# A change to a kernel

A Trainium2 kernel in raw Bass. Each change is traced through the code before it is run; then its result is given, and at the end why.

## The inputs

From the reference program:

~~~python
kernel_name = 'mk_flamingo_gated_d4_seqx_r4_ca3a4e'
~~~

The reference program's inputs, by name, type and shape:

~~~text
x: float32 [2, 1024, 256]
ctx_512: float32 [2, 64, 128]
g_xattn: float32 [4]
g_ffn: float32 [4]
L0_xattn_Wq: float32 [256, 1024]
L0_xattn_Wk: float32 [128, 1024]
L0_xattn_Wv: float32 [128, 1024]
L0_xattn_Wo: float32 [1024, 256]
L0_xattn_bo: float32 [256]
L0_ffn_Wr: float32 [256, 8]
L0_ffn_W1: float32 [8, 256, 1024]
L0_ffn_W2: float32 [8, 1024, 256]
L1_xattn_Wq: float32 [256, 256]
L1_xattn_bq: float32 [256]
L1_xattn_Wk: float32 [128, 256]
L1_xattn_bk: float32 [256]
L1_xattn_Wv: float32 [128, 256]
L1_xattn_bv: float32 [256]
L1_ffn_base_W: float32 [256, 256]
L1_ffn_base_b: float32 [256]
L1_ffn_disc_mu: float32 [8, 256]
L1_ffn_disc_sigma: float32 [8, 256]
L1_ffn_down_W: float32 [8, 256, 64]
L1_ffn_down_b: float32 [8, 64]
L1_ffn_up_W: float32 [8, 64, 256]
L1_ffn_up_b: float32 [8, 256]
L1_ffn_conv_W: float32 [8, 256, 256]
L1_ffn_conv_b: float32 [8, 256]
L2_xattn_Wq: float32 [256, 256]
L2_xattn_Wkv: float32 [512, 128]
L2_xattn_Wo: float32 [256, 256]
L2_ffn_U1: float32 [256, 64]
L2_ffn_V1: float32 [64, 1024]
L2_ffn_b1: float32 [1024]
L2_ffn_U2: float32 [1024, 64]
L2_ffn_V2: float32 [64, 256]
L2_ffn_b2: float32 [256]
L3_xattn_ln1_g: float32 [256]
L3_xattn_ln1_b: float32 [256]
L3_xattn_ln2_g: float32 [256]
L3_xattn_ln2_b: float32 [256]
L3_xattn_a1_wq: float32 [16, 256, 32]
L3_xattn_a1_wk: float32 [16, 256, 32]
L3_xattn_a1_wv: float32 [16, 256, 32]
L3_xattn_a1_li1_w: float32 [512, 256]
L3_xattn_a1_li1_b: float32 [256]
L3_xattn_a1_lnx_g: float32 [256]
L3_xattn_a1_lnx_b: float32 [256]
L3_xattn_a1_lny_g: float32 [256]
L3_xattn_a1_lny_b: float32 [256]
L3_xattn_a1_ln3_g: float32 [256]
L3_xattn_a1_ln3_b: float32 [256]
L3_xattn_a1_li2_w: float32 [256, 1024]
L3_xattn_a1_li2_b: float32 [1024]
L3_xattn_a1_li3_w: float32 [1024, 256]
L3_xattn_a1_li3_b: float32 [256]
L3_xattn_a2_wq: float32 [16, 256, 32]
L3_xattn_a2_wk: float32 [16, 128, 32]
L3_xattn_a2_wv: float32 [16, 128, 32]
L3_xattn_a2_li1_w: float32 [512, 256]
L3_xattn_a2_li1_b: float32 [256]
L3_xattn_a2_lnx_g: float32 [256]
L3_xattn_a2_lnx_b: float32 [256]
L3_xattn_a2_lny_g: float32 [128]
L3_xattn_a2_lny_b: float32 [128]
L3_xattn_a2_ln3_g: float32 [256]
L3_xattn_a2_ln3_b: float32 [256]
L3_xattn_a2_li2_w: float32 [256, 1024]
L3_xattn_a2_li2_b: float32 [1024]
L3_xattn_a2_li3_w: float32 [1024, 256]
L3_xattn_a2_li3_b: float32 [256]
L3_ffn_ln_gamma: float32 [256]
L3_ffn_ln_beta: float32 [256]
L3_ffn_router_w: float32 [256, 8]
L3_ffn_gate_up_w: float32 [8, 256, 2048]
L3_ffn_down_w: float32 [8, 1024, 256]
L3_ffn_shared_gate_up_w: float32 [256, 512]
L3_ffn_shared_down_w: float32 [256, 256]
~~~

## The kernel

This version passes the check below. Parts that the changes do not touch are left out, as marked.

~~~python
from contextlib import ExitStack
import concourse.bass as bass
from concourse import mybir
F32 = mybir.dt.float32
I32 = mybir.dt.int32
BF16 = mybir.dt.bfloat16
ALU = mybir.AluOpType
ACT = mybir.ActivationFunctionType
AX_X = mybir.AxisListType.X
P = 128
D = 256
DC = D // P
B = 2
T = 2048
TILES = T // P
PAIRS = TILES // 2
TOK = T // B
KEYS = 64
KD = 128
# ... lines 20 to 22 left out
PAIR = 2 * P
# ... lines 24 to 27 left out
def named_semaphores(nc, stage):
    taken = []
    def sem(name):
        taken.append(nc.alloc_semaphore(f"{stage}_{name}"))
        return taken[-1]
    def clear_semaphores():
        nc.clear_and_free_semaphores(taken)
        nc.all_engine_barrier()
    return sem, clear_semaphores
def make_core(nc, ctx):
    def sb(name, shape, dtype=F32):
        return ctx.enter_context(nc.sbuf_tensor(name, shape, dtype))
    return {
        "nc": nc,
        "x": sb("x_tokens", [P, TILES, D]),
        "xt": sb("x_features", [P, DC, T]),
        "xn": sb("xn_tokens", [P, TILES, D]),
        "ident": sb("ident", [P, P]),
        "gate_attn": sb("gate_attn", [P, 4]),
        "gate_ffn": sb("gate_ffn", [P, 4]),
        "ctx_t": sb("ctx_t", [P, B * KEYS]),
        "ctx_norm_t": sb("ctx_norm_t", [P, B * KEYS]),
        "areas": [sb(f"weights{n}", [P, words]) for n, words in enumerate(AREA_WORDS)],
        "ps": ctx.enter_context(nc.psum_tensor("banks", [P, 8, 512], F32)),
# ... lines 52 to 69 left out
def fetch(sp, plan):
    loads, weights_in, _, _ = plan
    for dst, src in loads:
        sp.dma_start(dst, src).then_inc(weights_in, 16)
def tiles_of(tensor):
    return lambda i: tensor[:, i, :]
def pair_of(tensor, j):
    return tensor[:, 2 * j:2 * j + 2, :].rearrange("p u d -> p (u d)")
def rows(ap, n=P):
    return ap.rearrange("(a n) -> a n", a=1).partition_broadcast(n)
def columns(ap):
    return ap.rearrange("(c p) -> p c", p=P)
def newton_root(eng, drain, var, v, t, y):
    eng.tensor_scalar(v, var, EPS, None, ALU.add)
    drain()
    eng.tensor_scalar(y.bitcast(I32), v.bitcast(I32), -0.5, NEWTON_SEED, ALU.mult, ALU.add)
    drain()
    for step in range(3):
        eng.tensor_tensor(t, y, y, ALU.mult)
        drain()
        eng.tensor_tensor(t, t, v, ALU.mult)
        drain()
        eng.tensor_scalar(t, t, -0.5, 1.5, ALU.mult, ALU.add)
        drain()
        last = eng.tensor_tensor(y, t, y, ALU.mult)
        if step < 2:
            drain()
    return last
def vector_root(nc, dve, var, h, t, y):
    nc.vector.tensor_scalar(t, var, EPS, None, ALU.add)
    nc.vector.tensor_scalar(h, var, EPS, -0.5, ALU.add, ALU.mult)
    dve.drain()
    nc.vector.tensor_scalar(y.bitcast(I32), t.bitcast(I32), -0.5, NEWTON_SEED, ALU.mult, ALU.add)
    dve.drain()
    for step in range(3):
        nc.vector.tensor_tensor(t, y, y, ALU.mult)
        dve.drain()
        nc.vector.tensor_tensor(t, t, h, ALU.mult)
        dve.drain()
        nc.vector.scalar_tensor_tensor(y, t, 1.5, y, ALU.add, ALU.mult)
        dve.drain()
def layer_norm(core, ctx, sem, name, on_vector=False):
    nc, ps = core["nc"], core["ps"]
    def sb(part, shape):
        return ctx.enter_context(nc.sbuf_tensor(f"{name}_{part}", shape, F32))
    stats = sb("stats", [P, 2, 2, 6])
    mv = sb("mv", [P, 2, 2, 2])
    rs = sb("rs", [P, 2, 2])
# ... lines 118 to 121 left out
    def measure(dve, j, src):
        p = j % 2
        for u in range(2):
            nc.vector.bn_stats(stats[:, p, u, :], src(2 * j + u))
        dve.drain()
        nc.vector.bn_aggr(mv[:, p, 0, :], stats[:, p, 0, :])
        last = nc.vector.bn_aggr(mv[:, p, 1, :], stats[:, p, 1, :])
        if on_vector:
            dve.drain()
            vector_root(nc, dve, mv[:, p, :, 1], v[:, :], t[:, :], rs[:, p, :])
        else:
            last.then_inc(measured, 1)
    def root(pool, j):
# ... lines 135 to 138 left out
        newton_root(nc.gpsimd, pool.drain, mv[:, j % 2, :, 1], v[:, :], t[:, :], rs[:, j % 2, :]).then_inc(rooted, 1)
    def normalise(dve, j, src, dst):
# ... lines 141 to 143 left out
        for u in range(2):
            last = nc.vector.tensor_scalar(dst(2 * j + u), src(2 * j + u), mv[:, p, u, 0:1],
                                           rs[:, p, u:u + 1], ALU.subtract, ALU.mult)
        last.then_inc(normalised, 1)
    def turn(pe, j, src, bank=7):
# ... lines 149 to 151 left out
        for c in range(DC):
            for u in range(2):
                last = nc.tensor.transpose(ps[:, bank, c * PAIR + u * P:c * PAIR + (u + 1) * P],
                                           src(2 * j + u)[:, c * P:(c + 1) * P], core["ident"][:, :])
        last.then_inc(turned, 1)
    def store(act, j, dsts, bank=7):
        act.wait_ge(turned, j + 1)
        for dst, gamma, beta in dsts:
            if gamma is None:
                last = nc.scalar.activation(dst[:, :, PAIR * j:PAIR * (j + 1)],
                                            ps[:, bank, :].rearrange("p (c n) -> p c n", c=DC), ACT.Copy)
            else:
                for c in range(DC):
                    last = nc.scalar.activation(
                        dst[:, c, PAIR * j:PAIR * (j + 1)], ps[:, bank, c * PAIR:(c + 1) * PAIR],
# ... lines 167 to 250 stand in the diff
    chunks = HEADS * width // P
    per = P // width
    with ExitStack() as ctx:
        def sb(part, shape):
            return ctx.enter_context(nc.sbuf_tensor(f"{name}_{part}", shape, F32))
        _, weights_in, weights_total, (finish, bias_row, gb) = plan
        wq_t, wo, turns, wk, wv = finish(sb)
        sem, clear_semaphores = named_semaphores(nc, name)
# ... lines 259 to 266 left out
        norm_measure, norm_root, norm_normalise, norm_turn, norm_store, norm_stored = layer_norm(core, ctx, sem, name + "_norm")
# ... lines 268 to 276 left out
        gamma, beta = (gb[:, 0, :], gb[:, 1, :]) if norm_out else (None, None)
        folds = []
        for c in range(chunks):
            for b in range(B):
                for dc in range(DC):
                    folds.append((c, wq_t[:, c, dc * P:(dc + 1) * P],
                                  blk[:, c % 2, 0, b].rearrange("p h k -> p (h k)"), per * KEYS,
                                  fold_q[:, b, dc, c * per * KEYS:(c + 1) * per * KEYS]))
                for m in range(per // 2):
# ... lines 286 to 297 stand in the diff
                                        pattern=[[-width, per]], channel_multiplier=1).then_inc(mask_set, 1)
                pool.wait_ge(mask_set, 2)
                nc.gpsimd.affine_select(out=mask[:, :], in_=mask[:, :], compare_op=ALU.is_ge, fill=0.0,
                                        base=width - 1, pattern=[[width, per]],
                                        channel_multiplier=-1).then_inc(mask_made, 1)
                if bias:
                    pool.wait_ge(bias_made, 1)
                for j in range(PAIRS):
                    if bias:
                        for u in range(2):
                            i = 2 * j + u
                            last = nc.gpsimd.tensor_tensor(out_tile(i), source(i), bias_row[:, :], ALU.add)
                        last.then_inc(bias_added, 1)
                    if j >= 1:
                        norm_root(pool, j - 1)
# ... lines 313 to 318 stand in the diff
                        pe.wait_ge(w_stored, n - 1)
                    for q, src in enumerate(srcs):
                        last = nc.tensor.transpose(ps[:, n % 2, q * P:(q + 1) * P], src, core["ident"][:, :])
                    last.then_inc(w_turned, 1)
                pe.wait_ge(w_stored, len(turns))
                def keys_values(c):
                    if c >= 2:
                        pe.wait_ge(kv_stored, c - 1)
                    nc.tensor.matmul(ps[:, c % 2, 0:P], wk[:, c * P:(c + 1) * P], context[:, :],
                                     start=True, stop=True)
                    nc.tensor.matmul(ps[:, c % 2, P:2 * P], wv[:, c * P:(c + 1) * P], context[:, :],
# ... lines 330 to 341 left out
                for i in range(TILES + 5):
                    if i < TILES:
# ... lines 344 to 346 left out
                        for h in range(2):
                            for dc in range(DC):
                                last = nc.tensor.matmul(ps[:, 2 * (i % 2) + h, :], core["xt"][:, dc, i * P:(i + 1) * P],
# ... lines 350 to 352 left out
                    if 1 <= i <= TILES:
# ... lines 354 to 357 left out
                        for c in range(HK // P):
                            last = nc.tensor.transpose(ps[:, 4 + c // 4, (c % 4) * P:(c % 4 + 1) * P],
                                                       ex[:, k % 2, 2 * c:2 * c + 2, :].rearrange("p h k -> p (h k)"),
                                                       core["ident"][:, :])
                        last.then_inc(probs_turned, 1)
                    if i >= 5 and i % 2 == 1:
                        norm_turn(pe, (i - 5) // 2, tiles_of(core["xn"]))
                    if 2 <= i <= TILES + 1:
# ... lines 366 to 369 left out
                        for c in range(HK // P):
                            last = nc.tensor.matmul(ps[:, 6, 0:D],
                                                    pt[:, k % 2, c * P:(c + 1) * P],
                                                    fold_v[:, k // (TILES // B), c, :],
                                                    start=(c == 0), stop=(c == HK // P - 1))
# ... lines 375 to 380 stand in the diff
                def store_kv(c):
                    act.wait_ge(kv_ready, c + 1)
                    nc.scalar.activation(kv[:, c].rearrange("p a b k -> p (a b k)"), ps[:, c % 2, 0:2 * P],
                                         ACT.Copy).then_inc(kv_stored, 1)
                store_kv(0)
                for n, (c, _, _, cols, dst) in enumerate(folds):
# ... lines 387 to 389 left out
                    nc.scalar.activation(dst, ps[:, 2 + n % 4, 0:cols], ACT.Copy).then_inc(fold_stored, 1)
                for i in range(TILES + 5):
                    if i < TILES:
                        act.wait_ge(centred, i + 1)
                        nc.scalar.activation(ex[:, i % 2], ex[:, i % 2], ACT.Exp, scale=scale).then_inc(exped, 1)
                    if 1 <= i <= TILES:
# ... lines 396 to 398 left out
                            act.wait_ge(out_ready, k - 1)
                        nc.scalar.activation(pt[:, k % 2, :], ps[:, 4:6, :].rearrange("p a n -> p (a n)"),
                                             ACT.Copy).then_inc(probs_stored, 1)
                    if i >= 5 and i % 2 == 1:
# ... lines 403 to 408 stand in the diff
                elif gate is None:
                    nc.vector.tensor_copy(bias_row[:, 0:1], bias_row[:, 0:1]).then_inc(bias_made, 1)
                else:
                    nc.vector.tensor_scalar(bias_row[:, :], bias_row[:, :], gate, None, ALU.mult).then_inc(bias_made, 1)
# ... lines 413 to 424 left out
                for i in range(TILES + 3):
# ... lines 426 to 435 left out
                    if i < TILES:
# ... lines 437 to 442 left out
                        nc.vector.tensor_tensor(ex[:, i % 2], scores,
                                                mx[:, i % 2, :].unsqueeze(2).to_broadcast([P, HEADS, KEYS]),
                                                ALU.subtract).then_inc(centred, 1)
                    if i >= 4 and i % 2 == 0:
                        norm_normalise(dve, (i - 4) // 2, out_tile, tiles_of(core["xn"]))
                    if 2 <= i <= TILES + 1:
                        k = i - 2
                        dve.wait_ge(out_ready, k + 1)
                        if bias:
# ... lines 452 to 458 left out
                        if k % 2 == 1:
                            dve.drain()
                            norm_measure(dve, k // 2, out_tile)
        clear_semaphores()
def attention_weights(a, layout, bias, norm_out):
    def make(carve):
        loads, finish = layout(carve)
        bias_row, gb = carve([P, D]), carve([P, 2, DC])
        if bias:
            loads = loads + [(bias_row[:, :], rows(a[bias]))]
        if norm_out:
            loads = loads + [(gb[:, k, :], columns(a[n])) for k, n in enumerate(norm_out)]
# ... lines 471 to 504 left out
def stage_experts(core, a, name, *, top, rows_tiles, capacity, plan, following, w1, w2, swiglu, gate,
                  norm_behind=True):
    nc, ps = core["nc"], core["ps"]
# ... lines 508 to 512 left out
    with ExitStack() as ctx:
        def sb(part, shape, dtype=F32):
            return ctx.enter_context(nc.sbuf_tensor(f"{name}_{part}", shape, dtype))
        sem, clear_semaphores = named_semaphores(nc, name)
# ... lines 517 to 529 left out
        if norm_behind:
            norm_measure, norm_root, norm_normalise, norm_turn, norm_store, norm_stored = layer_norm(core, ctx, sem, name + "_norm", on_vector=True)
# ... lines 532 to 563 left out
        _, weights_in, weights_total, (wr, gb, s1, s2) = plan
# ... lines 565 to 577 left out
        with nc.Block() as block:
# ... lines 579 to 626 left out
            def _(pool):
# ... lines 628 to 635 left out
                nc.gpsimd.affine_select(out=tri[:, :], in_=tri[:, :], compare_op=ALU.is_gt, fill=0.0, base=0,
                                        pattern=[[1, P]], channel_multiplier=-1).then_inc(made, 1)
# ... lines 638 to 669 left out
                        last = nc.tensor.matmul(ps[:, 0, i * E:(i + 1) * E], core["xt"][:, dc, i * P:(i + 1) * P],
                                                wr[:, dc, :], start=(dc == 0), stop=(dc == DC - 1))
# ... lines 672 to 762 left out
                        norm_turn(pe, j, tiles_of(core["xn"]))
            @block.scalar
            def _(act):
# ... lines 766 to 772 left out
                def store_rows(jj, p):
# ... lines 774 to 777 left out
                    if affine:
                        for c in range(DC):
                            last = nc.scalar.activation(xrt[:, p, c, :], ps[:, 7, c * PAIR:(c + 1) * PAIR], ACT.Identity,
                                                        bias=gb[:, 1, c:c + 1], scale=gb[:, 0, c:c + 1])
# ... lines 782 to 824 left out
            def _(dve):
# ... lines 826 to 835 left out
                tt(pr[:, :, :], logits, over_experts(col[:, 0, :]), ALU.subtract).then_inc(shifted, 1)
# ... lines 837 to 983 left out
        clear_semaphores()
# ... lines 985 to 994 left out
def stage_one_head(core, a, plan, following):
    nc, ps = core["nc"], core["ps"]
    gate = core["gate_attn"][:, 1:2]
    BK = B * KEYS
    with ExitStack() as ctx:
        _, weights_in, weights_total, (wq, wq_t, wk, wv, bq, bk, bv) = plan
        def sb(part, shape):
            return ctx.enter_context(nc.sbuf_tensor(f"l1a_{part}", shape, F32))
        sem, clear_semaphores = named_semaphores(nc, "l1a")
# ... lines 1004 to 1009 left out
        norm_measure, norm_root, norm_normalise, norm_turn, norm_store, norm_stored = layer_norm(core, ctx, sem, "l1a_norm", on_vector=True)
# ... lines 1011 to 1019 left out
        with nc.Block() as block:
            @block.sync
            def _(sp):
                fetch(sp, following)
            @block.gpsimd
            def _(pool):
                nc.gpsimd.memset(ex[:, :, :, :, :], 0.0).then_inc(zeroed, 1)
            @block.tensor
            def _(pe):
# ... lines 1029 to 1035 left out
                    nc.tensor.matmul(ps[:, 1, ec * BK:(ec + 1) * BK], wk[:, ec * P:(ec + 1) * P], core["ctx_t"][:, :],
                                     start=True, stop=True)
                nc.tensor.matmul(ps[:, 2, 0:D], core["ctx_t"][:, :], wv[:, :], start=True, stop=True).then_inc(kv_ready, 1)
# ... lines 1039 to 1073 left out
                        norm_turn(pe, j - 3, tiles_of(core["xn"]))
# ... lines 1075 to 1084 left out
            def _(act):
# ... lines 1086 to 1088 left out
                for ec in range(DC):
                    last = nc.scalar.activation(keys_t[:, ec, :], ps[:, 1, ec * BK:(ec + 1) * BK], ACT.Identity,
                                                bias=bk[:, ec:ec + 1])
# ... lines 1092 to 1108 left out
            def _(dve):
# ... lines 1110 to 1115 left out
                for j in range(PAIRS + 3):
# ... lines 1117 to 1125 left out
                    if j < PAIRS:
# ... lines 1127 to 1136 left out
                        nc.vector.tensor_tensor(own(j), own(j), mx[:, j % 2, :].unsqueeze(2).to_broadcast([P, 2, KEYS]),
                                                ALU.subtract).then_inc(centred, 1)
# ... lines 1139 to 1147 left out
        clear_semaphores()
# ... lines 1149 to 1151 left out
        base = carve([P, DC, D])
# ... lines 1153 to 1161 left out
def stage_adapter(core, a, plan, following):
    nc, ps = core["nc"], core["ps"]
    gate = core["gate_ffn"][:, 1:2]
    R = 64
    with ExitStack() as ctx:
        _, weights_in, weights_total, (base, base_row, mu, sigma, down_b, up_b, conv_b) = plan
        def sb(part, shape, dtype=F32):
            return ctx.enter_context(nc.sbuf_tensor(f"l1f_{part}", shape, dtype))
        sem, clear_semaphores = named_semaphores(nc, "l1f")
# ... lines 1171 to 1177 left out
        norm_measure, norm_root, norm_normalise, norm_turn, norm_store, norm_stored = layer_norm(core, ctx, sem, "l1f_norm", on_vector=True)
# ... lines 1179 to 1229 left out
        with nc.Block() as block:
            @block.sync
            def _(sp):
                fetch(sp, following)
# ... lines 1234 to 1276 left out
                    last = nc.tensor.transpose(ps[0:E, 2, b * P:(b + 1) * P], hot[:, b, :], core["ident"][:, :])
# ... lines 1278 to 1309 left out
                                nc.tensor.matmul(out, core["xt"][:, dc, i * P:(i + 1) * P], base_t[:, dc, :],
                                                 start=(dc == 0), stop=False)
# ... lines 1312 to 1315 left out
                        norm_turn(pe, j - 3, tiles_of(core["xn"]))
            @block.scalar
            def _(act):
# ... lines 1319 to 1323 left out
                nc.scalar.activation(junk[:, 0:1], core["xt"][:, 0, 0:1], ACT.Copy).then_inc(squares_made, 1)
# ... lines 1325 to 1337 left out
                for j in range(PAIRS + 3):
                    if j < PAIRS:
# ... lines 1340 to 1342 left out
                        nc.scalar.activation(ht[:, j % 2, :], ps[:, 2 + j % 2, 0:PAIR], ACT.Relu,
                                             bias=down_col[:, j // (PAIRS // B):j // (PAIRS // B) + 1]).then_inc(hid_stored, 1)
# ... lines 1345 to 1405 left out
        clear_semaphores()
# ... lines 1407 to 1431 left out
def stage_low_rank(core, a, plan, following):
    nc, ps = core["nc"], core["ps"]
    gate = core["gate_ffn"][:, 2:3]
    R = 64
    with ExitStack() as ctx:
        _, weights_in, weights_total, (u1, v1, u2, v2, b1, b2) = plan
        def sb(part, shape):
            return ctx.enter_context(nc.sbuf_tensor(f"l2f_{part}", shape, F32))
        sem, clear_semaphores = named_semaphores(nc, "l2f")
# ... lines 1441 to 1443 left out
        norm_measure, norm_root, norm_normalise, norm_turn, norm_store, norm_stored = layer_norm(core, ctx, sem, "l2f_norm", on_vector=True)
# ... lines 1445 to 1447 left out
        with nc.Block() as block:
            @block.sync
            def _(sp):
                fetch(sp, following)
            @block.gpsimd
            def _(pool):
                for n, padding in enumerate((u1[:, :, R:P], v1[R:P, :], u2[:, :, R:P], v2[R:P, :])):
                    if n >= 1:
                        pool.wait_ge(zeroed, n)
                    nc.gpsimd.memset(padding, 0.0).then_inc(zeroed, 1)
                pool.wait_ge(zeroed, 4)
                pool.wait_ge(bias_made, 1)
                for j in range(PAIRS):
                    for u in range(2):
                        i = 2 * j + u
                        last = nc.gpsimd.tensor_tensor(core["x"][:, i, :], core["x"][:, i, :], b2[:, :], ALU.add)
                    last.then_inc(bias_added, 1)
# ... lines 1465 to 1472 left out
                        last = nc.tensor.matmul(ps[:, 6 + j % 2, 0:PAIR], u1[:, dc, :], core["xt"][:, dc, PAIR * j:PAIR * (j + 1)],
                                                start=(dc == 0), stop=(dc == DC - 1))
# ... lines 1475 to 1508 left out
            def _(act):
# ... lines 1510 to 1516 left out
                for j in range(PAIRS + 1):
                    if j + 1 < PAIRS:
                        store_p(j + 1)
                    if j < PAIRS:
                        for f in range(FC):
# ... lines 1522 to 1525 left out
                            nc.scalar.activation(ht[:, j % 2, f, :], ps[:, n % 4, 0:PAIR], ACT.Gelu_apprx_tanh,
                                                 bias=b1[:, f:f + 1]).then_inc(hid_stored, 1)
# ... lines 1528 to 1534 left out
            def _(dve):
                dve.wait_ge(weights_in, weights_total)
                nc.vector.tensor_scalar(b2[:, :], b2[:, :], gate, None, ALU.mult).then_inc(bias_made, 1)
                for j in range(PAIRS):
                    dve.wait_ge(out_ready, j + 1)
                    dve.wait_ge(bias_added, j + 1)
                    x2 = pair_of(core["x"], j)
                    nc.vector.scalar_tensor_tensor(x2, ps[:, 5, :], gate, x2, ALU.mult, ALU.add).then_inc(out_added, 1)
                    dve.drain()
                    norm_measure(dve, j, tiles_of(core["x"]))
                    norm_normalise(dve, j, tiles_of(core["x"]), tiles_of(core["xn"]))
        clear_semaphores()
# ... lines 1547 to 1553 left out
        return nc.dram_tensor(name, shape, dtype, kind="Internal").ap()
# ... lines 1555 to 1571 left out
def stage_self_project(core, a, x1, scratch, plan, following):
    nc, ps = core["nc"], core["ps"]
    q_k_parts, v_scratch, out_scratch = scratch
    HD = L3_HEADS * L3_WIDTH
    BANKS = HD // PAIR
    with ExitStack() as ctx:
        _, weights_in, weights_total, (wq, wk, wv, ln1, gb) = plan
        def sb(part, shape, dtype=F32):
            return ctx.enter_context(nc.sbuf_tensor(f"l3p_{part}", shape, dtype))
        sem, clear_semaphores = named_semaphores(nc, "l3p")
# ... lines 1582 to 1585 left out
        norm1_measure, norm1_root, norm1_normalise, norm1_turn, norm1_store, norm1_stored = layer_norm(core, ctx, sem, "l3p_norm1", on_vector=True)
        norm2_measure, norm2_root, norm2_normalise, norm2_turn, norm2_store, norm2_stored = layer_norm(core, ctx, sem, "l3p_norm2", on_vector=True)
# ... lines 1588 to 1591 left out
        with nc.Block() as block:
# ... lines 1593 to 1625 left out
                        norm2_turn(pe, j, tiles_of(core["xn"]))
# ... lines 1627 to 1649 left out
            def _(act):
                act.wait_ge(weights_in, weights_total)
                def high(k, m):
# ... lines 1653 to 1656 left out
                    nc.scalar.activation(parts[:, k % 2, 0, m, :], ps[:, m, :], ACT.Copy,
                                         scale=L3_WIDTH ** -0.5 if m < BANKS else 1.0).then_inc(high_made, 1)
# ... lines 1659 to 1675 left out
            def _(dve):
                def remainder(k, m):
                    n = 2 * BANKS * k + m
                    dve.wait_ge(high_made, n + 1)
                    nc.vector.scalar_tensor_tensor(rest[:, m, :], ps[:, m, :], L3_WIDTH ** -0.5 if m < BANKS else 1.0,
                                                   parts[:, k % 2, 0, m, :], ALU.mult, ALU.subtract).then_inc(rest_made, 1)
                def low(k, m):
                    dve.wait_ge(mid_made, 2 * BANKS * k + m + 1)
                    nc.vector.tensor_tensor(parts[:, k % 2, 2, m, :], rest[:, m, :], parts[:, k % 2, 1, m, :],
                                            ALU.subtract).then_inc(low_made, 1)
                dve.wait_ge(weights_in, weights_total)
                def both_norms(j):
                    norm1_measure(dve, j, tiles_of(core["xn"]))
                    norm1_normalise(dve, j, tiles_of(core["xn"]), tiles_of(x1))
                    affine_rows(nc, dve, x1[:, 2 * j:2 * j + 2, :], ln1)
                    norm2_measure(dve, j, tiles_of(x1))
                    norm2_normalise(dve, j, tiles_of(x1), tiles_of(core["xn"]))
# ... lines 1693 to 1702 left out
        clear_semaphores()
# ... lines 1704 to 1708 left out
def stage_self_attention(core, scratch, following):
    nc, ps = core["nc"], core["ps"]
# ... lines 1711 to 1733 left out
    with ExitStack() as ctx:
        def sb(part, shape, dtype=F32):
            return ctx.enter_context(nc.sbuf_tensor(f"l3s_{part}", shape, dtype))
# ... lines 1737 to 1755 left out
        with nc.Fori(0, ENTRIES // 2) as jj:
            sem, clear_semaphores = named_semaphores(nc, "l3s")
# ... lines 1758 to 1761 left out
            with nc.Block() as block:
                @block.sync
                def _(sp):
                    load(sp, 2 * jj + 1, 1)
                    sp.wait_ge(out_ready, KC)
                    load(sp, 2 * jj + 2, 0)
                    for p in range(2):
                        sp.wait_ge(out_stored, KC * (p + 1))
                        sp.dma_start(out_scratch[bass.ds(2 * jj + p, 1)].rearrange("a p n -> p (a n)"),
                                     heads_out[:, p, :]).then_inc(out_sent, 16)
                    sp.wait_ge(out_sent, 32)
                @block.gpsimd
                def _(pool):
                    for v in range(2 * UNITS):
                        si = tile_of(v)
                        pool.wait_ge(inverted, v + 1)
                        nc.gpsimd.tensor_tensor(ex[v % RING][:, si * P:], ex[v % RING][:, si * P:],
                                                sm[:, v % RING:v % RING + 1].to_broadcast([P, TOK - si * P]), ALU.mult)
                        pool.drain()
                        nc.gpsimd.affine_select(out=ex[v % RING][:, si * P:(si + 1) * P], in_=ex[v % RING][:, si * P:(si + 1) * P],
                                                compare_op=ALU.is_gt, fill=0.0, base=0, pattern=[[1, P]],
                                                channel_multiplier=-1).then_inc(masked, 1)
# ... lines 1784 to 1840 left out
                def store_turned(eng, op, v, side):
# ... lines 1842 to 1844 left out
                    for g, (u, c0, size) in enumerate(groups):
# ... lines 1846 to 1853 left out
                        if side == 0:
                            last = op.activation(dst, src, ACT.Copy)
# ... lines 1856 to 1859 left out
                def _(act):
                    for v in range(2 * UNITS + OUT):
                        if v >= STORE:
                            store_turned(act, nc.scalar, v - STORE, 0)
                        if v < 2 * UNITS:
                            act.wait_ge(measured, v + 1)
                            if v >= RING:
                                act.wait_ge(turned, BANKFULS * ((v - RING) // UNITS) + groups_through((v - RING) % UNITS))
                            nc.scalar.activation(ex[v % RING][:, :], ps[:, 2 * (v % 2):2 * (v % 2) + 2, :].rearrange("p a n -> p (a n)"),
                                                 ACT.Exp, bias=mx[:, v % RING:v % RING + 1],
                                                 accum_out=sm[:, v % RING:v % RING + 1]).then_inc(exped, 1)
                        if v >= OUT and (v - OUT) % R == R - 1:
                            w = (v - OUT) // R
                            act.wait_ge(out_ready, w + 1)
                            si = ORDER[w % KC]
                            copy_bank(nc, heads_out[:, w // KC, si * P:(si + 1) * P],
                                      ps[:, 6 + w % 2, 0:P]).then_inc(out_stored, 1)
                @block.vector
                def _(dve):
                    for v in range(2 * UNITS + OUT):
                        if v < 2 * UNITS:
                            dve.wait_ge(scores_ready, v + 1)
                            nc.vector.tensor_reduce(mx[:, v % RING:v % RING + 1],
                                                    ps[:, 2 * (v % 2):2 * (v % 2) + 2, :].rearrange("p a n -> p (a n)"),
                                                    AX_X, ALU.max, negate=True).then_inc(measured, 1)
                        if v >= STORE:
                            store_turned(dve, nc.vector, v - STORE, 1)
                        if 1 <= v <= 2 * UNITS:
                            dve.wait_ge(exped, v)
                            nc.vector.reciprocal(sm[:, (v - 1) % RING:(v - 1) % RING + 1],
                                                 sm[:, (v - 1) % RING:(v - 1) % RING + 1]).then_inc(inverted, 1)
            clear_semaphores()
# ... lines 1892 to 1894 left out
def self_out_weights(a):
    def make(carve):
# ... lines 1897 to 1899 left out
        loads = [(w[:, :, :], a["L3_xattn_a1_li1_w"].rearrange("(g p) n -> p g n", p=P)),
                 (bias_row[:, :], rows(a["L3_xattn_a1_li1_b"])),
                 (gb[:, 0, :], columns(a["L3_xattn_a1_ln3_g"])), (gb[:, 1, :], columns(a["L3_xattn_a1_ln3_b"]))]
        return loads, (w, bias_row, gb)
    return make
def stage_self_out(core, a, x1, xo, scratch, plan, following):
    nc, ps = core["nc"], core["ps"]
    q_k_parts, v_scratch, out_scratch = scratch
    G = GROUPS
    with ExitStack() as ctx:
        _, weights_in, weights_total, (w, bias_row, gb) = plan
        def sb(part, shape):
            return ctx.enter_context(nc.sbuf_tensor(f"l3o_{part}", shape, F32))
        sem, clear_semaphores = named_semaphores(nc, "l3o")
        bias_added, out_ready, out_added = sem("bias_added"), sem("out_ready"), sem("out_added")
        heads_in = [sem(f"heads_in{j}") for j in range(PAIRS)]
        norm_measure, norm_root, norm_normalise, norm_turn, norm_store, norm_stored = layer_norm(core, ctx, sem, "l3o_norm", on_vector=True)
        heads = sb("heads", [P, 4, G, PAIR])
        def xo_tile(i):
            return xo[:, i, :]
# ... lines 1920 to 1932 stand in the diff
                for j in range(PAIRS):
                    for u in range(2):
                        last = nc.gpsimd.tensor_tensor(xo_tile(2 * j + u), x1[:, 2 * j + u, :], bias_row[:, :], ALU.add)
                    last.then_inc(bias_added, 1)
            @block.tensor
            def _(pe):
                pe.wait_ge(weights_in, weights_total)
                for j in range(PAIRS + 2):
                    if j < PAIRS:
                        pe.wait_ge(heads_in[j], 16)
                        if j >= 2:
                            pe.wait_ge(out_added, j - 1)
                        for u in range(2):
                            for g in range(G):
                                last = nc.tensor.matmul(ps[:, j % 2, u * D:(u + 1) * D], heads[:, j % 4, g, u * P:(u + 1) * P],
                                                        w[:, g, :], start=(g == 0), stop=(g == G - 1))
                        last.then_inc(out_ready, 1)
                    if j >= 2:
                        norm_turn(pe, j - 2, tiles_of(core["xn"]))
            @block.scalar
            def _(act):
                act.wait_ge(weights_in, weights_total)
                for j in range(PAIRS):
                    norm_store(act, j, [(core["xt"], gb[:, 0, :], gb[:, 1, :])])
            @block.vector
            def _(dve):
                for j in range(PAIRS):
                    dve.wait_ge(out_ready, j + 1)
                    dve.wait_ge(bias_added, j + 1)
                    x2 = pair_of(xo, j)
                    nc.vector.tensor_tensor(x2, ps[:, j % 2, :], x2, ALU.add).then_inc(out_added, 1)
                    dve.drain()
                    norm_measure(dve, j, xo_tile)
                    norm_normalise(dve, j, xo_tile, tiles_of(core["xn"]))
        clear_semaphores()
def mlp_weights(a, pfx, second):
    def make(carve):
# ... lines 1970 to 1972 left out
        loads = [(w2[:, :, :], a[pfx + "li2_w"].rearrange("(c p) n -> p c n", p=P)), (b2[:, :], columns(a[pfx + "li2_b"])),
                 (w3[:, :, :], a[pfx + "li3_w"].rearrange("(c p) n -> p c n", p=P)), (b3[:, :], rows(a[pfx + "li3_b"]))]
        if second:
            loads += [(gb[:, k, :], columns(a["L3_ffn_" + n])) for k, n in enumerate(("ln_gamma", "ln_beta"))]
        else:
            ln2 = carve([P, 2, D])
            loads += [(gb[:, k, :], columns(a["L3_xattn_a2_lnx_" + n])) for k, n in enumerate("gb")]
            loads += [(ln2[:, k, :], rows(a["L3_xattn_ln2_" + n])) for k, n in enumerate("gb")]
        return loads, (w2, b2, w3, b3, gb, ln2)
    return make
def stage_mlp(core, x1, xo, second, plan, following):
    nc, ps = core["nc"], core["ps"]
    name = "l3m2" if second else "l3m1"
    gate = core["gate_attn"][:, 3:4]
    with ExitStack() as ctx:
        _, weights_in, weights_total, (w2, b2, w3, b3, gb, ln2) = plan
        def sb(part, shape):
            return ctx.enter_context(nc.sbuf_tensor(f"{name}_{part}", shape, F32))
        sem, clear_semaphores = named_semaphores(nc, name)
        summed, hid_ready, hid_stored = sem("summed"), sem("hid_ready"), sem("hid_stored")
        out_ready, out_added = sem("out_ready"), sem("out_added")
        norm1_measure, norm1_root, norm1_normalise, norm1_turn, norm1_store, norm1_stored = layer_norm(core, ctx, sem, name + "_norm1", on_vector=True)
        norm2_measure, norm2_root, norm2_normalise, norm2_turn, norm2_store, norm2_stored = layer_norm(core, ctx, sem, name + "_norm2", on_vector=True)
# ... lines 1996 to 1998 left out
        whole, middle = (tiles_of(core["x"]), tiles_of(core["xn"])) if second else (x1_tile, x1_tile)
        with nc.Block() as block:
            @block.sync
            def _(sp):
                fetch(sp, following)
            @block.gpsimd
            def _(pool):
                pool.wait_ge(weights_in, weights_total)
                for j in range(PAIRS):
                    for u in range(2):
                        i = 2 * j + u
                        nc.gpsimd.tensor_tensor(xo[:, i, :], xo[:, i, :], x1[:, i, :], ALU.add)
                    pool.drain()
                    for u in range(2):
                        i = 2 * j + u
                        last = nc.gpsimd.tensor_tensor(xo[:, i, :], xo[:, i, :], b3[:, :], ALU.add)
                    last.then_inc(summed, 1)
# ... lines 2016 to 2030 left out
                        norm2_turn(pe, j - 3, tiles_of(core["xn"]))
# ... lines 2032 to 2042 left out
            def _(act):
                act.wait_ge(weights_in, weights_total)
                for j in range(PAIRS + 3):
                    if j < PAIRS:
                        for f in range(FC):
                            n = FC * j + f
                            act.wait_ge(hid_ready, n + 1)
                            if f == 0 and j >= 2:
                                act.wait_ge(out_ready, j - 1)
                            nc.scalar.activation(ht[:, j % 2, f, :], ps[:, n % 4, 0:PAIR], ACT.Gelu,
                                                 bias=b2[:, f:f + 1]).then_inc(hid_stored, 1)
                    if j >= 3:
                        norm2_store(act, j - 3, [(core["xt"], gb[:, 0, :], gb[:, 1, :])])
            @block.vector
            def _(dve):
                dve.wait_ge(weights_in, weights_total)
                for j in range(PAIRS):
# ... lines 2060 to 2077 left out
                    norm2_normalise(dve, j, middle, tiles_of(core["xn"]))
        clear_semaphores()
# ... lines 2080 to 2094 left out
def layer_3(core, a, plans):
    nc = core["nc"]
    scratch = self_attention_scratch(nc)
    with ExitStack() as ctx:
        x1 = ctx.enter_context(nc.sbuf_tensor("l3_x1", [P, TILES, D], F32))
        stage_self_project(core, a, x1, scratch, plans["l3p"], None)
        stage_self_attention(core, scratch, plans["l3o"])
        xo = ctx.enter_context(nc.sbuf_tensor("l3_xo", [P, TILES, D], F32))
        stage_self_out(core, a, x1, xo, scratch, plans["l3o"], plans["l3m1"])
        stage_mlp(core, x1, xo, False, plans["l3m1"], plans["l3a"])
        stage_attention(core, a, "l3a", 32, 32 ** -0.5, plans["l3a"], plans["l3m2"], tiles_of(x1), tiles_of(xo),
                        None, True, True, core["ctx_norm_t"])
        stage_mlp(core, x1, xo, True, plans["l3m2"], plans["l3f"])
    stage_experts(core, a, "l3f", top=2, rows_tiles=TOP2_TILES, capacity=None, plan=plans["l3f"], following=None,
                  w1="L3_ffn_gate_up_w", w2="L3_ffn_down_w", swiglu=True, gate=core["gate_ffn"][:, 3:4],
                  norm_behind=False)
def build_program(nc, a, out):
    a = dict(a, out=out)
    with ExitStack() as ctx:
        ctx.enter_context(nc.allow_non_contiguous_dma(reason="vectors of up to 1024 values, one per partition"))
        core = make_core(nc, ctx)
# ... lines 2116 to 2127 left out
                                   ("L3_ffn_shared_gate_up_w", "L3_ffn_shared_down_w")),
        }
        plans = {name: plan_weights(core, n % 2, name, make) for n, (name, make) in enumerate(makes.items())}
        with ExitStack() as first_ctx:
            def carve(shape):
# ... lines 2133 to 2141 stand in the diff
        stage_adapter(core, a, plans["l1f"], plans["l2a"])
        stage_attention(core, a, "l2a", 16, 16 ** -0.5, plans["l2a"], plans["l2f"], tiles_of(core["x"]), tiles_of(core["x"]),
                        core["gate_attn"][:, 2:3], None, None, core["ctx_t"])
        stage_low_rank(core, a, plans["l2f"], plans["l3p"])
        layer_3(core, a, plans)
_INS = ['x', 'ctx_512', 'g_xattn', 'g_ffn', 'L0_xattn_Wq', 'L0_xattn_Wk', 'L0_xattn_Wv', 'L0_xattn_Wo', 'L0_xattn_bo',
# ... lines 2148 to 2156 left out
        'L3_xattn_a2_lnx_b', 'L3_xattn_a2_lny_g', 'L3_xattn_a2_lny_b', 'L3_xattn_a2_ln3_g', 'L3_xattn_a2_ln3_b',
# ... lines 2158 to 2160 left out
def kernel(**inputs):
# ... lines 2162 to 2167 left out
    for name in _INS:
        array = _np.ascontiguousarray(inputs[name])
        arrays[f"in_{name}_dram"] = array
        args[name] = nc.dram_tensor(f"in_{name}_dram", array.shape, _mybir.dt.from_np(array.dtype),
# ... lines 2172 to 2176 left out
~~~

## The check

Each version is built for the chip and then run in the instruction-level simulator with its race detector on. The run must end, and the outputs must be finite and agree with the reference within bounds. A version can fail by a data race, a semaphore race, a deadlock, NaN or inf, wrong values, a read of memory that it has not written, or a refusal by the build. The simulator fills memory that was never written with NaN and refuses most reads of bytes that still belong to an earlier tile.

## Change 1, to the kernel above

~~~diff
--- before.py
+++ after.py
@@ -167,84 +167,86 @@
                         ACT.Identity, bias=beta[:, c:c + 1], scale=gamma[:, c:c + 1])
         last.then_inc(stored, 1)
     return measure, root, normalise, turn, store, stored
-def stage_start(core, a, following):
+def opening(core, a, ctx, sem):
     nc, ps = core["nc"], core["ps"]
-    with ExitStack() as ctx:
-        def sb(name, shape):
-            return ctx.enter_context(nc.sbuf_tensor(name, shape, F32))
-        sem, clear_semaphores = named_semaphores(nc, "start")
-        x_in, small_in = [sem(f"x_in{j}") for j in range(PAIRS)], sem("small_in")
-        ident_zero, ident_made = sem("ident_zero"), sem("ident_made")
-        ctx_measured, ctx_rooted, ctx_normalised = sem("ctx_measured"), sem("ctx_rooted"), sem("ctx_normalised")
-        ctx_turned = sem("ctx_turned")
-        norm_measure, norm_root, norm_normalise, norm_turn, norm_store, norm_stored = layer_norm(core, ctx, sem, "norm")
-        c_in = sb("c_in", [P, KD])
-        c_norm = sb("c_norm", [P, KD])
-        c_stats, c_mv, c_small = sb("c_stats", [P, 6]), sb("c_mv", [P, 2]), sb("c_small", [P, 3])
-        c_gb = sb("c_gb", [P, 2])
-        g_in = sb("g_in", [P, 8])
-        with nc.Block() as block:
-            @block.sync
-            def _(sp):
-                for j in range(PAIRS):
-                    sp.dma_start(core["x"][:, 2 * j:2 * j + 2, :],
-                                 a["x"].rearrange("b (t p) d -> p (b t) d", p=P)[:, 2 * j:2 * j + 2, :]).then_inc(x_in[j], 16)
-                fetch(sp, following)
-            @block.scalar
-            def _(act):
-                act.dma_start(c_in[:, :], a["ctx_512"].rearrange("b k d -> (b k) d")).then_inc(small_in, 16)
-                act.dma_start(g_in[:, 0:4], rows(a["g_xattn"])).then_inc(small_in, 16)
-                act.dma_start(g_in[:, 4:8], rows(a["g_ffn"])).then_inc(small_in, 16)
-                act.dma_start(c_gb[:, 0:1], columns(a["L3_xattn_a2_lny_g"])).then_inc(small_in, 16)
-                act.dma_start(c_gb[:, 1:2], columns(a["L3_xattn_a2_lny_b"])).then_inc(small_in, 16)
-                act.wait_ge(small_in, 80)
-                nc.scalar.activation(core["gate_attn"][:, :], g_in[:, 0:4], ACT.Tanh)
-                nc.scalar.activation(core["gate_ffn"][:, :], g_in[:, 4:8], ACT.Tanh)
-                act.wait_ge(ctx_turned, 2)
-                nc.scalar.activation(core["ctx_t"][:, :], ps[:, 0, 0:P], ACT.Copy)
-                nc.scalar.activation(core["ctx_norm_t"][:, :], ps[:, 1, 0:P], ACT.Identity,
-                                     bias=c_gb[:, 1:2], scale=c_gb[:, 0:1])
-                for j in range(PAIRS):
-                    norm_store(act, j, [(core["xt"], None, None)])
-            @block.gpsimd
-            def _(pool):
-                nc.gpsimd.memset(core["ident"][:, :], 0.0).then_inc(ident_zero, 1)
-                pool.wait_ge(ident_zero, 1)
-                nc.gpsimd.affine_select(out=core["ident"][:, :], in_=core["ident"][:, :], compare_op=ALU.not_equal,
-                                        fill=1.0, base=0, pattern=[[-1, P]],
-                                        channel_multiplier=1).then_inc(ident_made, 1)
-                pool.wait_ge(ctx_measured, 1)
-                newton_root(nc.gpsimd, pool.drain, c_mv[:, 1:2], c_small[:, 0:1], c_small[:, 1:2],
-                            c_small[:, 2:3]).then_inc(ctx_rooted, 1)
-                for j in range(PAIRS):
-                    norm_root(pool, j)
-            @block.vector
-            def _(dve):
-                dve.wait_ge(small_in, 80)
-                nc.vector.bn_stats(c_stats[:, :], c_in[:, :])
-                dve.drain()
-                nc.vector.bn_aggr(c_mv[:, :], c_stats[:, :]).then_inc(ctx_measured, 1)
-                dve.wait_ge(ctx_rooted, 1)
-                nc.vector.tensor_scalar(c_norm[:, :], c_in[:, :], c_mv[:, 0:1], c_small[:, 2:3],
-                                        ALU.subtract, ALU.mult).then_inc(ctx_normalised, 1)
-                for j in range(PAIRS + 1):
-                    if j < PAIRS:
-                        dve.wait_ge(x_in[j], 16)
-                        norm_measure(dve, j, tiles_of(core["x"]))
-                    if j >= 1:
-                        norm_normalise(dve, j - 1, tiles_of(core["x"]), tiles_of(core["xn"]))
-            @block.tensor
-            def _(pe):
-                pe.wait_ge(ident_made, 1)
-                pe.wait_ge(small_in, 80)
-                nc.tensor.transpose(ps[:, 0, 0:P], c_in[:, :], core["ident"][:, :]).then_inc(ctx_turned, 1)
-                pe.wait_ge(ctx_normalised, 1)
-                nc.tensor.transpose(ps[:, 1, 0:P], c_norm[:, :], core["ident"][:, :]).then_inc(ctx_turned, 1)
-                for j in range(PAIRS):
-                    norm_turn(pe, j, tiles_of(core["xn"]))
-        clear_semaphores()
+    def sb(name, shape):
+        return ctx.enter_context(nc.sbuf_tensor(f"open_{name}", shape, F32))
+    x_in, small_in = [sem(f"x_in{j}") for j in range(PAIRS)], sem("small_in")
+    ident_zero, ident_made = sem("ident_zero"), sem("ident_made")
+    ctx_normalised, ctx_turned, ctx_stored = sem("ctx_normalised"), sem("ctx_turned"), sem("ctx_stored")
+    x_normalised, x_turned, x_stored = sem("x_normalised"), sem("x_turned"), sem("x_stored")
+    c_in, c_norm = sb("c_in", [P, KD]), sb("c_norm", [P, KD])
+    c_stats, c_mv, c_small = sb("c_stats", [P, 6]), sb("c_mv", [P, 2]), sb("c_small", [P, 3])
+    c_gb, g_in = sb("c_gb", [P, 2]), sb("g_in", [P, 8])
+    stats, mv = sb("stats", [P, TILES, 6]), sb("mv", [P, TILES, 2])
+    h, t, rs = sb("h", [P, TILES]), sb("t", [P, TILES]), sb("rs", [P, TILES])
+    def sync(sp):
+        for j in range(PAIRS):
+            sp.dma_start(core["x"][:, 2 * j:2 * j + 2, :],
+                         a["x"].rearrange("b (t p) d -> p (b t) d", p=P)[:, 2 * j:2 * j + 2, :]).then_inc(x_in[j], 16)
+    def scalar(act):
+        act.dma_start(c_in[:, :], a["ctx_512"].rearrange("b k d -> (b k) d")).then_inc(small_in, 16)
+        act.dma_start(g_in[:, 0:4], rows(a["g_xattn"])).then_inc(small_in, 16)
+        act.dma_start(g_in[:, 4:8], rows(a["g_ffn"])).then_inc(small_in, 16)
+        act.dma_start(c_gb[:, 0:1], columns(a["L3_xattn_a2_lny_g"])).then_inc(small_in, 16)
+        act.dma_start(c_gb[:, 1:2], columns(a["L3_xattn_a2_lny_b"])).then_inc(small_in, 16)
+        act.wait_ge(small_in, 80)
+        nc.scalar.activation(core["gate_attn"][:, :], g_in[:, 0:4], ACT.Tanh)
+        nc.scalar.activation(core["gate_ffn"][:, :], g_in[:, 4:8], ACT.Tanh)
+        act.wait_ge(ctx_turned, 2)
+        nc.scalar.activation(core["ctx_t"][:, :], ps[:, 0, 0:P], ACT.Copy)
+        nc.scalar.activation(core["ctx_norm_t"][:, :], ps[:, 1, 0:P], ACT.Identity,
+                             bias=c_gb[:, 1:2], scale=c_gb[:, 0:1]).then_inc(ctx_stored, 1)
+        for j in range(PAIRS):
+            act.wait_ge(x_turned, j + 1)
+            nc.scalar.activation(core["xt"][:, :, PAIR * j:PAIR * (j + 1)],
+                                 ps[:, 6 + j % 2, :].rearrange("p (c n) -> p c n", c=DC), ACT.Copy).then_inc(x_stored, 1)
+    def gpsimd(pool):
+        nc.gpsimd.memset(core["ident"][:, :], 0.0).then_inc(ident_zero, 1)
+        pool.wait_ge(ident_zero, 1)
+        nc.gpsimd.affine_select(out=core["ident"][:, :], in_=core["ident"][:, :], compare_op=ALU.not_equal,
+                                fill=1.0, base=0, pattern=[[-1, P]], channel_multiplier=1).then_inc(ident_made, 1)
+    def vector(dve):
+        dve.wait_ge(small_in, 80)
+        nc.vector.bn_stats(c_stats[:, :], c_in[:, :])
+        dve.drain()
+        nc.vector.bn_aggr(c_mv[:, :], c_stats[:, :])
+        dve.drain()
+        vector_root(nc, dve, c_mv[:, 1:2], c_small[:, 0:1], c_small[:, 1:2], c_small[:, 2:3])
+        nc.vector.tensor_scalar(c_norm[:, :], c_in[:, :], c_mv[:, 0:1], c_small[:, 2:3],
+                                ALU.subtract, ALU.mult).then_inc(ctx_normalised, 1)
+        for i in range(TILES):
+            if i % 2 == 0:
+                dve.wait_ge(x_in[i // 2], 16)
+            nc.vector.bn_stats(stats[:, i, :], core["x"][:, i, :])
+        dve.drain()
+        for i in range(TILES):
+            nc.vector.bn_aggr(mv[:, i, :], stats[:, i, :])
+        dve.drain()
+        vector_root(nc, dve, mv[:, :, 1], h[:, :], t[:, :], rs[:, :])
+        for i in range(TILES):
+            nc.vector.tensor_scalar(core["xn"][:, i, :], core["x"][:, i, :], mv[:, i, 0:1], rs[:, i:i + 1],
+                                    ALU.subtract, ALU.mult).then_inc(x_normalised, 1)
+    def tensor(pe):
+        pe.wait_ge(ident_made, 1)
+        pe.wait_ge(small_in, 80)
+        nc.tensor.transpose(ps[:, 0, 0:P], c_in[:, :], core["ident"][:, :]).then_inc(ctx_turned, 1)
+        pe.wait_ge(ctx_normalised, 1)
+        nc.tensor.transpose(ps[:, 1, 0:P], c_norm[:, :], core["ident"][:, :]).then_inc(ctx_turned, 1)
+        for j in range(PAIRS):
+            pe.wait_ge(x_normalised, 2 * j + 2)
+            if j >= 2:
+                pe.wait_ge(x_stored, j - 1)
+            for c in range(DC):
+                for u in range(2):
+                    last = nc.tensor.transpose(ps[:, 6 + j % 2, c * PAIR + u * P:c * PAIR + (u + 1) * P],
+                                               core["xn"][:, 2 * j + u, c * P:(c + 1) * P], core["ident"][:, :])
+            last.then_inc(x_turned, 1)
+        pe.wait_ge(x_stored, PAIRS)
+        pe.wait_ge(ctx_stored, 1)
+    return {"sync": sync, "scalar": scalar, "gpsimd": gpsimd, "vector": vector, "tensor": tensor}
 def stage_attention(core, a, name, width, scale, plan, following, source, out_tile, gate, bias,
-                    norm_out, context):
+                    norm_out, context, opens=False):
     nc, ps = core["nc"], core["ps"]
     HEADS = 16
     HK = HEADS * KEYS
@@ -286,12 +288,18 @@
                     folds.append((c, blk[:, c % 2, 1, b, 2 * m:2 * m + 2].rearrange("p h k -> p (h k)"),
                                   wo[:, c, :], D, fold_v[:, b, c * per // 2 + m, :]))
         per_chunk = len(folds) // chunks
+        before = opening(core, a, ctx, sem) if opens else {}
         with nc.Block() as block:
             @block.sync
             def _(sp):
+                if opens:
+                    before["sync"](sp)
+                    fetch(sp, plan)
                 fetch(sp, following)
             @block.gpsimd
             def _(pool):
+                if opens:
+                    before["gpsimd"](pool)
                 nc.gpsimd.memset(mask[:, :], 1.0).then_inc(mask_set, 1)
                 pool.wait_ge(mask_set, 1)
                 nc.gpsimd.affine_select(out=mask[:, :], in_=mask[:, :], compare_op=ALU.is_ge, fill=0.0, base=0,
@@ -313,6 +321,8 @@
                 norm_root(pool, PAIRS - 1)
             @block.tensor
             def _(pe):
+                if opens:
+                    before["tensor"](pe)
                 pe.wait_ge(weights_in, weights_total)
                 for n, (srcs, _) in enumerate(turns):
                     if n >= 2:
@@ -375,6 +385,8 @@
                         last.then_inc(out_ready, 1)
             @block.scalar
             def _(act):
+                if opens:
+                    before["scalar"](act)
                 for n, (srcs, dst) in enumerate(turns):
                     act.wait_ge(w_turned, n + 1)
                     nc.scalar.activation(dst, ps[:, n % 2, 0:P * len(srcs)], ACT.Copy).then_inc(w_stored, 1)
@@ -403,6 +415,8 @@
                         norm_store(act, (i - 5) // 2, [(core["xt"], gamma, beta)])
             @block.vector
             def _(dve):
+                if opens:
+                    before["vector"](dve)
                 dve.wait_ge(weights_in, weights_total)
                 if not bias:
                     pass
@@ -1920,13 +1934,14 @@
         with nc.Block() as block:
             @block.sync
             def _(sp):
-                fetch(sp, following)
                 for j in range(PAIRS):
                     b, at = j // (PAIRS // B), (j % (PAIRS // B)) * PAIR
                     if j >= 4:
                         sp.wait_ge(out_ready, j - 3)
                     sp.dma_start(heads[:, j % 4], out_scratch[b * G:(b + 1) * G, :, at:at + PAIR].rearrange("g p n -> p g n")
                                  ).then_inc(heads_in[j], 16)
+                    if j == 3:
+                        fetch(sp, following)
             @block.gpsimd
             def _(pool):
                 pool.wait_ge(weights_in, weights_total)
@@ -2133,9 +2148,8 @@
                 return first_ctx.enter_context(nc.sbuf_tensor(f"l0a_weights{nc.next_id()}", shape, F32))
             loads, needed = attention_weights(a, layout_l0(a), "L0_xattn_bo", None)(carve)
             plan = (loads, nc.alloc_semaphore("l0a_weights_in"), 16 * len(loads), needed)
-            stage_start(core, a, plan)
             stage_attention(core, a, "l0a", 64, 64 ** -0.5, plan, plans["l0f"], tiles_of(core["x"]), tiles_of(core["x"]),
-                            core["gate_attn"][:, 0:1], True, None, core["ctx_t"])
+                            core["gate_attn"][:, 0:1], True, None, core["ctx_t"], opens=True)
         stage_experts(core, a, "l0f", top=1, rows_tiles=E, capacity=T // E, plan=plans["l0f"], following=plans["l1a"],
                       w1="L0_ffn_W1", w2="L0_ffn_W2", swiglu=False, gate=core["gate_ffn"][:, 0:1])
         stage_one_head(core, a, plans["l1a"], plans["l1f"])
~~~

### Trace

1. The diff, hunk by hunk.
 - `stage_start` becomes `opening`. It allocates `open_*` buffers (`c_in`, `c_norm`, `stats`, `mv`, `h`, `t`, `rs` and others) and semaphores `x_in0..7`, `small_in`, `ident_*`, `ctx_*`, `x_*`. It returns five per-engine functions. Its own Block and its `clear_semaphores()` are gone, and the root moves from Pool to Vector.
 - `stage_attention` gains `opens=False`, calls `opening`, and runs each function at the head of the matching engine body. Sync also does `fetch(sp, plan)`.
 - The Tensor, Scalar and Vector hunks insert `before[...]` ahead of the old first lines.
 - `stage_self_out`: `fetch(sp, following)` moves to after the load with j == 3.
 - `build_program`: the call to `stage_start` goes and `opens=True` is passed for l0a.

2. Waits that go with the removed block. The old end of the Block and `clear_semaphores()`, with its `nc.all_engine_barrier()`, put the opening's products before everything attention reads. Those products are `x`, `xt`, `xn`, `ident`, `ctx_t`, `ctx_norm_t`, `gate_attn`, `gate_ffn` and the PSUM banks. Each now needs its own edge to every engine that reads it within l0a.

3. Opening on Vector. `dve.wait_ge(small_in, 80)`: five DMAs of 16 each make 80, so all must be complete. `bn_stats`, drain, `bn_aggr`, drain, then `vector_root` with h=`c_small[:, 0:1]`, t=`[:, 1:2]`, y=`[:, 2:3]`. Inside it, t = var+EPS and h = -0.5(var+EPS), drain, seed y from t, drain; then t=y·y, drain, t=t·h, drain, y=(t+1.5)·y, drain. That is the same Newton step as `newton_root`, and it ends on a drain before `c_norm` reads y. For x, i=0, 2, ..., 14 wait on `x_in[0..7]`. `stats` is [128,16,6] and `mv[:, :, 1]` is [128,16], matching `h`, `t` and `rs`. Every read of what Vector itself wrote follows the write and a drain.

4. Opening on Tensor and Scalar. Tensor waits `ident_made` and `small_in` 80, transposes `c_in` into bank 0, waits `ctx_normalised` 1, then transposes into bank 1. Scalar waits `ctx_turned` 2 and reads both banks. For x: j=0 waits `x_normalised` 2 and uses bank 6; j=1 waits 4 and uses bank 7; j=2 waits 6 and `x_stored` 1, so bank 6 has been read out; j=7 waits 16 and `x_stored` 6. Sixteen normalise instructions each increment once, so 16 is reached. Scalar waits `x_turned` j+1. The columns `c*PAIR + u*P` cover 512 fp32, one bank. Could this cycle? Vector's opening waits only on DMAs, Tensor waits on Vector, Pool and Scalar, and Scalar at j waits only for Tensor's j. No ring appears.

5. Does attention on Tensor start with live banks or unfinished operands? It ends the opening with `pe.wait_ge(x_stored, PAIRS)` and `pe.wait_ge(ctx_stored, 1)`. `ctx_stored` is on the second context activation; `ctx_t` is the one before it on ScalarE, whose queue the Trainium skill calls strict FIFO, and `x_stored` 8 comes later still. So `ctx_t`, `xt` and banks 0, 1, 6 and 7 are closed for Tensor.

6. Does Pool overwrite `x` too early? `source` and `out_tile` are both `tiles_of(core["x"])`, so Pool adds the bias in place. It waits `pool.wait_ge(bias_made, 1)`; Vector issues that increment after its sixteen normalise reads and after its waits on all `x_in`. Vector is strict FIFO, so the DMA writes and the statistics reads come first. `xn` is rewritten by the later normalise, which Vector reaches only after waits on `out_ready`, themselves raised by Tensor after its opening transposes. That place is ordered.

7. `gate_attn`: who writes it, and who reads it first? Scalar writes it in the opening:
 `act.wait_ge(small_in, 80)`
 `nc.scalar.activation(core["gate_attn"][:, :], g_in[:, 0:4], ACT.Tanh)`
 This instruction carries no increment. For l0a, `gate` is `core["gate_attn"][:, 0:1]` and `bias` is True, so after its opening Vector runs
 `dve.wait_ge(weights_in, weights_total)`, passes `if not bias`, passes `elif gate is None`, and reaches
 `nc.vector.tensor_scalar(bias_row[:, :], bias_row[:, :], gate, None, ALU.mult).then_inc(bias_made, 1)`.

8. Is there any path from that Tanh to this read? Vector's waits up to this point are `small_in` 80, `x_in[0]` to `x_in[7]` at 16, and `weights_in`. `small_in` comes from DMAs issued before the Tanh; the Tanh itself waits on it. `x_in` and `weights_in` come from DMAs the Sync queue issues, and `before["sync"]` and `fetch` contain no wait on Scalar. Scalar's first increments after the Tanh are `ctx_stored` and `x_stored`, and only Tensor waits on those in the printed opening. The lines between the opening's end and the bias multiply are all printed, so no omitted wait can stand between them. The Trainium skill says engines run in parallel and synchronise only through semaphores, and that unsynced access to the same memory is a hazard. Column 0 of `gate_attn` is thus written by Scalar and read by Vector with nothing ordering the two.

9. Does timing hide it? Vector does some fifty instructions in between, so the Tanh probably finishes first and the value read is probably right. A likely finish time is not an edge; a detector that follows semaphores still has two unordered accesses. The later residual use of the gate comes after `out_ready`, which follows Tensor's wait on `x_stored`, so only the bias multiply is exposed. `gate_ffn` is first read after l0a's closing barrier.

10. Remaining places. Bytes of `open_*` per partition: 512+512 for `c_in` and `c_norm`, 384 for `stats`, 128 for `mv`, 3·64 for `h`, `t` and `rs`, and under 100 for the small ones, under 2 KiB before padding. The total cannot be formed from the printed lines. `fetch(sp, plan)` is issued before `following`, and l0a's weights have their own carved buffers, so they do not collide with the alternating area.

11. `stage_self_out`: j=0..3 load four slots without a wait, then the fetch runs, then j=4 waits `out_ready` 1, which needs only `heads_in[0]` and l3o's weights, fetched earlier. The fetch still runs exactly once, so the next stage's `weights_total` is met.

12. Weighing: numbers, banks and semaphore counts hold, and no deadlock is visible. The one fault is the gate read in step 8, unordered on every schedule since the barrier that used to order it is gone. The forecast is a data race reported between Scalar's Tanh write of `gate_attn` and Vector's scaling of `bias_row`. The doubt is whether the detector goes by order or by actual overlap.

Verdict before the run: it fails with a data race (chance of passing: 10 in 100).

### Result

The version failed with a data race.

~~~text
RaceCondition: Single-core race (core 0)
READ(gate_attn) without proper synchronization with prior op WRITE(gate_attn) which is Activation instruction #6, but this READ is only synchronized with Activation instructions through #0.
Prior Instruction I-980 : ACT Activation wait:S[l0a_small_in]>=80 out=[dt.float32@gate_attn_set:[[4, 128], [1, 4]]] in=[dt.float32@open_g_in_set:[[8, 128], [1, 4]], 0, 1, 0] func=ActivationFunctionType.Tanh 
Current Instruction I-1328 : DVE TensorScalarPtr wait:S[l0a_weights_in]>=80 out=[dt.float32@l0a_weights53_set:[[256, 128], [1, 256]]] in=[dt.float32@l0a_weights53_set:[[256, 128], [1, 256]], dt.float32@gate_attn_set:[[4, 128], [1, 1]]] op0=AluOpType.mult reverse0=False op1=AluOpType.bypass reverse1=False apply_transpose=False is_tensor_scalar_addr=False is_scalar_tensor_tensor=False is_tensor_tensor_scan=False negate_second_output=False  update:S[l0a_bias_made]++1
~~~

## Trying a fix

Step 8 found it: I-980, Activation #6, is the Tanh writing `gate_attn`; I-1328 is Vector's `bias_row` scaling, which waits only on `l0a_weights_in` at 80 and is synchronised through Activation #0. Vector needs a count raised at or after #6; `ctx_stored` already is.

~~~diff
--- before.py
+++ after.py
@@ -228,4 +228,5 @@
             nc.vector.tensor_scalar(core["xn"][:, i, :], core["x"][:, i, :], mv[:, i, 0:1], rs[:, i:i + 1],
                                     ALU.subtract, ALU.mult).then_inc(x_normalised, 1)
+        dve.wait_ge(ctx_stored, 1)
     def tensor(pe):
         pe.wait_ge(ident_made, 1)
~~~

`ctx_stored` is raised by a later activation than both Tanhs, so waiting for 1 orders the gate write before the scaling. No ring arises: Scalar needs `ctx_turned` 2, which needs `ctx_normalised`, raised before the new wait. The count is reached once, and no semaphore or byte is added. Pool's write of `x` and `xn`'s reuse look ordered. The remaining doubt is a second fault behind the first, in left-out lines or in `stage_self_out`. Chance of passing: 88 in 100.

The patched version passed the check.

The run confirms that waiting for `ctx_stored` at 1 gives the gate read its missing edge, and that the check then finds no second fault; the patched version was not run on a chip. The patch cures the race. The wait covers more than the gate needs: Vector now also waits for both context activations. The rest of the change stands, but no run tested the `stage_self_out` hunk alone.

## Why change 1 failed

Before the change, `clear_semaphores()` at the end of `stage_start`, with its `nc.all_engine_barrier()`, separated the gate write from attention's read. The rule is from the Trainium skill's architecture page: engines run in parallel and synchronise only through semaphores, and unsynced access to shared memory is a real hazard. Nothing on a chip forces the Tanh to finish first, so a stale gate is possible there, though Vector's long opening makes it unlikely (not run).

The trace in hindsight. Steps 7 and 8 decided it, and they hold. One figure is loose: step 9's "some fifty instructions in between" should be 75 compute instructions: 1+1 for the context statistics, 12 in its `vector_root`, 1 for `c_norm`, then 16, 16, 12 and 16 for the tokens, drains not counted. The finding does not rest on it. Step 9's claim about the later gate use rests on left-out lines. The closing doubt is settled: the checker goes by order, whatever the likely finish time. Of the patched version's other accesses, the pass shows only that the check accepts them.

To carry over. When a stage with a closing barrier is merged into the next, list each buffer it read or wrote and each engine that touches it afterwards, and find an ordering path, by semaphore, drain or barrier, for every pair of accesses by different engines, or of compute accesses by one engine other than TensorE, in which at least one access is a write, small per-partition scalars such as a gate included, and in one PSUM bank and quadrant for two engines' reads too.
